# A change to a kernel

A Trainium2 kernel in raw Bass. Each change is traced through the code before it is run; then its result is given, and at the end why.

## The inputs

The reference program's inputs, by name, type and shape:

~~~text
x: float32 [32, 100, 256]
ctx_1024: float32 [32, 361, 256]
mask_1x1xSxS2_fk1: float32 [1, 1, 100, 361]
L0_xattn_WQ: float32 [16, 256, 64]
L0_xattn_WK: float32 [16, 256, 64]
L0_xattn_WV: float32 [16, 256, 64]
L0_xattn_WO: float32 [1024, 256]
L0_ffn_W1: float32 [1024, 256]
L0_ffn_b1: float32 [1024]
L0_ffn_W2: float32 [256, 1024]
L0_ffn_b2: float32 [256]
~~~

## The kernel

This version passes the check below. Parts that the changes do not touch are left out, as marked.

~~~python
import numpy as np
import concourse.bass as bass
from concourse import mybir
F32 = mybir.dt.float32
F32R = mybir.dt.float32r
BF16 = mybir.dt.bfloat16
F16 = mybir.dt.float16
ALU = mybir.AluOpType
ACT = mybir.ActivationFunctionType
AX = mybir.AxisListType
RMAX = bass.bass_isa.ReduceOp.max
P = 128
B, T, D = 32, 100, 256
S = 361
H, DK = 16, 64
HD = H * DK
F = 1024
KD = D // P
NP_ = H // 2
NM = HD // P
NF = F // P
SE = S + 1
ST = 3
SP = ST * P
TB = 4
NB = B // TB
TW = TB * T
EPS = 1e-5
MAGIC = 1.5 * 2.0 ** 23
NEG = -3.0e38
CUT = 10
HT = H // 2
SV = S - (ST - 1) * P
CREDIT = 16
LN_STEPS = 7
RP = 4
JOBS = {("K", n): 2 * n - 1.8 for n in range(NP_ - 1)}
JOBS |= {("K", 7): 11.2, ("V", 0): -0.9, ("V", 1): 0.3, ("V", 2): 1.1, ("V", 3): 3.8, ("V", 4): 5.1, ("V", 5): 8.6,
         ("AT", 0): 13.1, ("WO", 0): 14.3, ("AT", 1): 21.1, ("WO", 1): 23.1}
def turn(events, part, in_last={}):
    if part == "last":
        events = events | in_last
    steps = sorted((t + H * (t < CUT), kind, n, int(t < CUT)) for (kind, n), t in events.items())
    assert all(CUT <= t < CUT + H for t, *_ in steps)
    keep = {"first": (1,), "whole": (0, 1), "last": (0,)}[part]
    return [(kind, n, later) for _, kind, n, later in steps if later in keep]
def with_heads(events, **lags):
    return events | {(kind, i): i + lag for kind, lag in lags.items() for i in range(H)}
def after_jobs(kinds, lags):
    return {(kind, n): t + lags[kind] for (kind, n), t in JOBS.items() if kind in kinds}
PE_STEPS = with_heads(JOBS, QK=0.0, T=3.4, PV=4.6)
ACT_STEPS = with_heads(after_jobs("K V AT".split(), {"K": 0.6, "V": 0.8, "AT": 0.4}), EXP=0.7, PH=1.2)
ACT_STEPS |= {("VM", n): JOBS["V", n] + 1.5 for n in range(2 * ST)}
ACT_STEPS |= {("C", 0): -4.1, ("C", 1): -4.05, ("Q", 0): -3.9, ("Q", 1): 0.9}
DVE_STEPS = with_heads(after_jobs("K V AT WO".split(), {"K": 0.9, "V": 1.2, "AT": 0.7, "WO": 0.85}), MAX=0.4, PT=3.7)
DVE_STEPS |= {("PL", i): i + 1.8 for i in range(0, H, 2)}
DVE_STEPS |= {("NORM", j): 2 * j + 1 + 5.0 for j in range(NP_)}
DVE_STEPS |= {("LN", n): 24.1 + 0.2 * n + 0.3 * (n > 2) for n in range(LN_STEPS)}
POOL_STEPS = {("PL", i): i + 1.8 for i in range(1, H, 2)} | {("VL", n): JOBS["V", n] + 1.9 for n in range(2 * ST)}
POOL_STEPS |= {("C", 0): -4.0, ("C", 1): -3.95, ("Q", 0): -3.8, ("Q", 1): 1.0}
POOL_STEPS |= {("RSTD", 0): 24.9}
LAST_DVE = {("WMAX", n): 11.5 + n for n in range(4)} | {("WSCALE", 0): 16.2} | {("WQ", n): 17.0 + n for n in range(4)}
LAST_ACT = {("WQ", n): 18.0 + n for n in range(4)}
LAST_POOL = {("WMAX", 0): 15.2}
S1, INV1, LO1, HI1, S2, INV2, LO2, HI2, TMP, ZP = range(10)
SW, INVW = 10, 12
def build(nc, x, ctxT, mask, wq, wk, wv, wo, w1T, b1, w2T, b2, out):
    base = (nc.sbuf_base + 31) // 32 * 32
    top = nc.sbuf_usable_end
    cursor = [base]
    def place(name, shape, dt, at=None):
        size = {F32: 4, F32R: 4, BF16: 2, F16: 2}[dt]
        n = size
        for d in shape[1:]:
            n *= d
        if at is None:
            at = cursor[0]
            cursor[0] = (at + n + 31) // 32 * 32
            assert cursor[0] <= top, (name, cursor[0], top)
        return nc.alloc_sbuf_tensor_at(name, shape, dt, offset=at)
# ... lines 81 to 100 left out
    sc = place("sc", [P, 16], F32)
    b1c = place("b1c", [P, NF], F32)
    negmagic = place("negmagic", [P, 1], F32)
# ... lines 104 to 131 left out
    p_h = place("p_h", [P, RP, SP], F16)
    p_l = place("p_l", [P, RP, SP], F16)
    pT = place("pT", [P, 2, 2 * ST, P], F16)
# ... lines 135 to 145 left out
    xb2 = place("xb2", [P, B, D], F32)
    yq_at = cursor[0]
    yq = place("yq", [P, B, D], BF16)
    yT = place("yT", [P, KD, B * T], BF16)
    hq = place("hq", [P, 2, NF, TW], BF16, at=yq_at)
    o_sb = place("o_sb", [P, 4, D], F32)
    hrange = place("hrange", [P, 2, NB], F32)
    hid = q_all[:, :].rearrange("p (c m t) -> p c m t", c=NB, m=NF)
    bank = [nc.alloc_psum_tensor(f"bank{n}", [P, 512], F32) for n in range(4)]
    proj = [bank[0], bank[1]]
    score = [bank[2], bank[3]]
    tp = [nc.alloc_psum_tensor(f"tp{n}", [P, 1024], F16) for n in range(2)]
    tpb = [tp[n][:, :].bitcast(BF16) for n in range(2)]
    obank = [nc.alloc_psum_tensor(f"ob{n}", [P, 512], F32) for n in range(2)]
    sem = nc.alloc_semaphore
# ... lines 161 to 167 left out
    s_xt, s_xth, s_xtl = sem("s_xt"), sem("s_xth"), sem("s_xtl")
    s_qp, s_qe = sem("s_qp"), [sem("s_qe0"), sem("s_qe1")]
    s_tick = sem("s_tick")
    s_zero, s_mb = sem("s_zero"), sem("s_mb")
# ... lines 172 to 174 left out
    s_kp, s_kh, s_k = sem("s_kp"), sem("s_kh"), sem("s_k")
    s_vp, s_vh, s_vr = sem("s_vp"), sem("s_vh"), sem("s_vr")
    s_vm, s_v = sem("s_vm"), sem("s_v")
    s_qk, s_max, s_exp, s_ph = sem("s_qk"), sem("s_max"), sem("s_exp"), sem("s_ph")
    s_pl = [sem("s_pl0"), sem("s_pl1")]
    s_t, s_pt, s_pv = sem("s_t"), sem("s_pt"), sem("s_pv")
    s_ri, s_nrm = sem("s_ri"), sem("s_nrm")
    s_ap, s_ah, s_at = sem("s_ap"), sem("s_ah"), sem("s_at")
    s_wp, s_x1, s_bs = sem("s_wp"), sem("s_x1"), sem("s_bs")
    s_w12 = [sem("s_w1"), sem("s_w2")]
    s_b12 = sem("s_b12")
    s_rl, s_xb = sem("s_rl"), sem("s_xb")
    s_wm, s_war, s_ws, s_wn, s_ln = sem("s_wm"), sem("s_war"), sem("s_ws"), sem("s_wn"), sem("s_ln")
    s_rd, s_ar, s_dve = sem("s_rd"), sem("s_ar"), sem("s_dve")
    s_wq1, s_ya, s_ha, s_yc, s_yq, s_yt, s_yT = sem("s_wq1"), sem("s_ya"), sem("s_ha"), sem("s_yc"), sem("s_yq"), sem("s_yt"), sem("s_yT")
    s_f1, s_ge, s_hr, s_hc, s_hq = sem("s_f1"), sem("s_ge"), sem("s_hr"), sem("s_hc"), sem("s_hq")
    s_f2, s_o = sem("s_f2"), sem("s_o")
    s_out = [sem(f"s_out{n}") for n in range(4)]
    def split3(eng, dst, lhs, rhs, first=True, final=True):
        (lh, ll), (rh, rl) = lhs, rhs
        eng.matmul(dst, lh, rh, start=first, stop=False)
        eng.matmul(dst, lh, rl, start=False, stop=False)
        return eng.matmul(dst, ll, rh, start=False, stop=final)
    def wait(eng, s, n):
        eng.wait_ge(s, n + CREDIT)
    def wait_alone(eng, s, n):
        wait(eng, s, n)
        eng.sem_inc(s_tick, 1)
    def chain(eng, s):
        count = [0]
        def link(ins):
            count[0] += 1
            ins.then_inc(s, 1)
            eng.wait_ge(s, count[0])
        return link
    def phase1_over(eng):
        wait(eng, s_qe[0], NB * NM // 2)
        wait(eng, s_qe[1], NB * NM // 2)
    def start(eng, sems):
        for s in sems:
            eng.sem_inc(s, CREDIT)
    def bank_of(part):
        order = [(kind, n) for kind, n, _ in turn(JOBS, part)]
        assert part == "last" or len(order) % 2 == 0
        return {key: proj[g % 2] for g, key in enumerate(order)}
    def halves(w1, w2):
        return [w[:, h * w.shape[1] // 2:(h + 1) * w.shape[1] // 2, :] for w in (w1, w2) for h in range(2)]
    def rows_of(n):
        return SV if n % ST == ST - 1 else P
    def low_p(eng, a, n):
        wait_alone(eng, s_ph, H * a + n + 1)
        eng.tensor_tensor(p_l[0:T, n % RP, 0:S], prob[0:T, n % RP, :], p_h[0:T, n % RP, 0:S],
                          ALU.subtract).then_inc(s_pl[n % 2], 1)
    def wait_low_p(eng, a, n):
        wait(eng, s_pl[n % 2], HT * a + n // 2 + 1)
    def x1_slot(b):
        return q_all[0:T, b * NM * T:b * NM * T + D] if isinstance(b, int) else \
            q_all[:, :].rearrange("p (b n) -> p b n", b=B)[0:T, b, 0:D]
    def yn_slot(a):
        return q_all[0:T, a * NM * T + D:a * NM * T + 2 * D] if isinstance(a, int) else \
            q_all[:, :].rearrange("p (b n) -> p b n", b=B)[0:T, a, D:2 * D]
    def yn_block(c):
        return q_all[:, :].rearrange("p (b n) -> p b n", b=B)[0:T, bass.ds(c * TB, TB), D:2 * D]
    def ln_finish(link, eng):
        me, ve, mo, vo = (stats[0:T, :, n] for n in (1, 2, 4, 5))
        link(eng.tensor_tensor(lnt[0:T, 0, :], me, mo, ALU.add))
        link(eng.tensor_tensor(lnt[0:T, 1, :], me, mo, ALU.subtract))
        link(eng.tensor_tensor(lnt[0:T, 2, :], ve, vo, ALU.add))
        link(eng.tensor_scalar(mean[0:T, :], lnt[0:T, 0, :], 0.5, None, ALU.mult))
        link(eng.tensor_tensor(lnt[0:T, 3, :], lnt[0:T, 1, :], lnt[0:T, 1, :], ALU.mult))
        link(eng.tensor_scalar(lnt[0:T, 3, :], lnt[0:T, 3, :], 0.25, EPS, ALU.mult, ALU.add))
        return eng.scalar_tensor_tensor(out=var[0:T, :], in0=lnt[0:T, 2, :], scalar=1.0 / D,
                                        in1=lnt[0:T, 3, :], op0=ALU.mult, op1=ALU.add)
# ... lines 248 to 250 left out
    def _(sp):
        def load_w(n, w):
            sp.dma_start(raws[n].rearrange("p (c n) -> p c n", c=KD),
                         w.rearrange("(c p) n -> p c n", p=P)).then_inc(s_wraw[n], 16)
        load_w(0, wq)
        for n in range(TB):
            sp.dma_start(xs[0:T, n * NB:(n + 1) * NB, :],
                         x[n * NB:(n + 1) * NB].rearrange("b t d -> t b d")).then_inc(s_x[n], 16)
        load_w(1, wk)
        load_w(2, wv)
        sp.dma_start(raws[3].rearrange("p (c n) -> p c n", c=NM),
                     wo.rearrange("(c p) n -> p c n", p=P)).then_inc(s_wraw[3], 16)
        sp.wait_ge(s_xn, NB)
        sp.dma_start(ctx_raw[:, :, :], ctxT[0].rearrange("(c p) s -> p c s", p=P)).then_inc(s_ctx, 16)
        phase1_over(sp)
        sp.dma_start(mask_b[0:T, :], mask).then_inc(s_msk, 16)
        with sp.Fori(0, B - 1) as b:
            wait(sp, s_q, 2 * (b + 1))
            sp.dma_start(x1_slot(b), x[b]).then_inc(s_xr, 16)
            wait(sp, s_c, KD * (b + 1))
            sp.dma_start(ctx_raw[:, :, :], ctxT[b + 1].rearrange("(c p) s -> p c s", p=P)).then_inc(s_ctx, 16)
        wait(sp, s_q, 2 * B)
        sp.dma_start(x1_slot(B - 1), x[B - 1]).then_inc(s_xr, 16)
        wait(sp, s_vp, 2 * ST * B)
        sp.dma_start(w1r[:, :, :], w1T.rearrange("(c p) n -> p c n", p=P)).then_inc(s_w12[0], 16)
        sp.dma_start(w2r[:, :, :], w2T.rearrange("(c p) n -> p c n", p=P)).then_inc(s_w12[1], 16)
        sp.dma_start(b1c[:, :], b1).then_inc(s_b12, 16)
        wait(sp, s_kp, NP_ * B)
        sp.dma_start(b2r[0:T, :], b2).then_inc(s_b12, 16)
        for n in range(4):
            sp.sem_inc(s_out[n], CREDIT)
        with sp.Fori(0, B - 3, 4) as b:
            for n in range(4):
                wait(sp, s_o, b + n + 1)
                sp.dma_start(out[b + n], o_sb[0:T, n, :]).then_inc(s_out[n], 16)
        for n in range(4):
            wait(sp, s_out[n], 16 * (B // 4))
    @block.gpsimd
    def _(pool):
        for m in (ident, ident16, identb):
            pool.memset(m[:, :], 0.0).then_inc(s_id0, 1)
        pool.memset(negmagic[:, :], -MAGIC).then_inc(s_id0, 1)
        for m in (red, wmax):
            pool.memset(m[:, :, :] if m is red else m[:, :], NEG).then_inc(s_id0, 1)
        pool.memset(mhalf[:, :], -0.5).then_inc(s_id0, 1)
        pool.wait_ge(s_id0, 7)
# ... lines 297 to 299 left out
        def low_w(n, hi, lo):
            pool.wait_ge(s_whi, n + 1)
            pool.tensor_tensor(lo[:, :, :].rearrange("p c n -> p (c n)"), raws[n],
                               hi[:, :, :].rearrange("p c n -> p (c n)").bitcast(F32), ALU.subtract).then_inc(s_wlo, 1)
        low_w(0, wq_h, wq_l)
        pool.wait_ge(s_st, B + 7)
        for bs in (slice(0, 2 * TB), slice(2 * TB, B)):
            pool.tensor_tensor(rstd[0:T, bs], var[0:T, bs], mhalf[0:T, bs], ALU.pow).then_inc(s_rs, 1)
        low_w(1, wk_h, wk_l)
        low_w(2, wv_h, wv_l)
        low_w(3, wo_h, wo_l)
        phase1_over(pool)
        start(pool, (s_rl, s_zero, s_c, s_q, s_v, s_pl[1]))
        for m in (ctx_h, ctx_l):
            pool.memset(m[:, :, S:SE].bitcast(F32), 0.0).then_inc(s_zero, 1)
        for m in (p_h, p_l, pT):
            pool.memset(m[:, :, :] if m is not pT else m[:, :, :, :], 0.0).then_inc(s_zero, 1)
        def pool_turn(b, part):
            for kind, n, later in turn(POOL_STEPS, part, LAST_POOL):
                a = b + later
                if kind == "C":
                    wait_alone(pool, s_ch, KD * a + n + 1)
                    pool.tensor_tensor(ctx_l[:, n, 0:S], ctx_raw[:, n, :], ctx_h[:, n, 0:S].bitcast(F32),
                                       ALU.subtract).then_inc(s_c, 1)
                elif kind == "Q":
                    ms = slice(n * NM // 2, (n + 1) * NM // 2)
                    wait_alone(pool, s_qh, 2 * a + n + 1)
                    pool.tensor_tensor(q_l[:, ms, :], q_slot[:, a, ms, :], q_h[:, ms, :].bitcast(F32),
                                       ALU.subtract).then_inc(s_q, 1)
                elif kind == "VL":
                    wait_alone(pool, s_vm, 2 * ST * a + n + 1)
                    pool.tensor_tensor(v3[n // ST][0:rows_of(n), n % ST, 2, :], v_rest[0:rows_of(n), n % 2, :],
                                       v3[n // ST][0:rows_of(n), n % ST, 1, :], ALU.subtract).then_inc(s_v, 1)
                elif kind == "PL":
                    low_p(pool, a, n)
                elif kind == "RSTD":
                    wait_alone(pool, s_ln, LN_STEPS * a + 3)
                    pool.tensor_tensor(row[0:T, 9:10], row[0:T, 8:9], mhalf[0:T, 0:1], ALU.pow).then_inc(s_rl, 1)
                else:
                    pool.wait_ge(s_wm, 4)
                    pool.partition_all_reduce(wglob[:, :], wmax[:, :], P, RMAX).then_inc(s_war, 1)
        pool_turn(-1, "first")
        with pool.Fori(0, B - 1) as b:
            pool_turn(b, "whole")
        pool_turn(B - 1, "last")
        pool.wait_ge(s_b12, 32)
        wait(pool, s_x1, 2 * B)
        def add_b2(b):
            pool.tensor_tensor(xb2[0:T, b, :], x1_slot(b), b2r[0:T, :], ALU.add).then_inc(s_xb, 1)
        for b in range(2):
            add_b2(b)
        pool.wait_ge(s_rd, 1)
        pool.partition_all_reduce(glob[:, 0, :], red[:, 0, :], P, RMAX).then_inc(s_ar, 1)
        with pool.Fori(2, B) as b:
            add_b2(b)
        pool.wait_ge(s_rd, 2)
        pool.partition_all_reduce(glob[:, 1, :], red[:, 1, :], P, RMAX).then_inc(s_ar, 1)
    @block.scalar
    def _(act):
        start(act, (s_qe[0], s_ge, s_yq))
        for n, hi in enumerate((wq_h, wk_h, wv_h, wo_h)):
            act.wait_ge(s_wraw[n], 16)
            act.activation(hi[:, :, :].rearrange("p c n -> p (c n)"), raws[n], ACT.Copy).then_inc(s_whi, 1)
        def x_high(c, par):
            for k in range(KD):
                act.wait_ge(s_xt, KD * c + k + 1)
                act.activation(xnT_h[:, par, k, :], score[k][:, 0:TW], ACT.Copy).then_inc(s_xth, 1)
        def q_out(c, m):
            act.wait_ge(s_qp, NM * c + m + 1)
            act.activation(q_slot[:, bass.ds(c * TB, TB), m, :], proj[0][:, 0:TW].rearrange("p (b t) -> p b t", b=TB),
                           ACT.Copy, scale=DK ** -0.5).then_inc(s_qe[0], 1)
        def q_chunk(c, par, more=True):
            q_out(c, 0)
            q_out(c, 2)
            if more:
                x_high(c + 1, 1 - par)
            q_out(c, 4)
            q_out(c, 6)
        x_high(0, 0)
        with act.Fori(0, NB - 3, 2) as c:
            q_chunk(c, 0)
            q_chunk(c + 1, 1)
        act.wait_ge(s_wlo, 4)
        q_chunk(NB - 2, 0)
        q_chunk(NB - 1, 1, False)
        phase1_over(act)
        start(act, (s_kh, s_vh, s_ah, s_exp, s_ph, s_ch, s_qh, s_vm))
        wait(act, s_zero, 5)
        def act_turn(b, part):
            banks = bank_of(part)
            for kind, n, later in turn(ACT_STEPS, part, LAST_ACT):
                a, ps = b + later, banks.get((kind, n))
                if kind == "EXP":
                    wait(act, s_max, H * a + n + 1)
                    act.activation(prob[0:T, n % RP, :], prob[0:T, n % RP, :], ACT.Exp, bias=nmax[0:T, n:n + 1],
                                   scale=-1.0, accum_out=sums[0:T, n:n + 1]).then_inc(s_exp, 1)
                elif kind == "PH":
                    wait(act, s_exp, H * a + n + 1)
                    wait(act, s_t, H * a + n + 1 - RP)
                    act.activation(p_h[0:T, n % RP, 0:S], prob[0:T, n % RP, :], ACT.Copy).then_inc(s_ph, 1)
                elif kind == "K":
                    wait(act, s_kp, NP_ * a + n + 1)
                    wait(act, s_qk, H * a + 2 * n - 2)
                    act.activation(k_h[:, n % 2, :], ps[:, 0:SE], ACT.Copy).then_inc(s_kh, 1)
                elif kind == "V":
                    wait(act, s_vp, 2 * ST * a + n + 1)
                    wait(act, s_pv, H * a + HT * (n // ST - 1))
                    act.activation(v3[n // ST][0:rows_of(n), n % ST, 0, :], ps[0:rows_of(n), :],
                                   ACT.Copy).then_inc(s_vh, 1)
                elif kind == "VM":
                    wait(act, s_vr, 2 * ST * a + n + 1)
                    act.activation(v3[n // ST][0:rows_of(n), n % ST, 1, :], v_rest[0:rows_of(n), n % 2, :],
                                   ACT.Copy).then_inc(s_vm, 1)
                elif kind == "AT":
                    wait(act, s_ap, 2 * a + n + 1)
                    wait(act, s_wp, 2 * a + n - 1)
                    act.activation(attT_h[:, 4 * n:4 * n + 4, :], ps[:, 0:4 * T].rearrange("p (m t) -> p m t", m=4),
                                   ACT.Copy).then_inc(s_ah, 1)
                elif kind == "C":
                    act.wait_ge(s_ctx, 16 * (a + 1))
                    wait(act, s_kp, NP_ * a)
                    wait(act, s_vp, 2 * ST * a)
                    act.activation(ctx_h[:, n, 0:S], ctx_raw[:, n, :], ACT.Copy).then_inc(s_ch, 1)
                elif kind == "WQ":
                    wait(act, s_kp, NP_ * B)
                    act.wait_ge(s_wn, n + 1)
                    act.activation(halves(w1q, w2q)[n], halves(w1r, w2r)[n], ACT.Identity,
                                   bias=negmagic[:, :]).then_inc(s_yq, 1)
                elif kind == "Q":
                    ms = slice(n * NM // 2, (n + 1) * NM // 2)
                    wait(act, s_qk, H * a + HT * (n - 1))
                    act.activation(q_h[:, ms, :], q_slot[:, a, ms, :], ACT.Copy).then_inc(s_qh, 1)
        act_turn(-1, "first")
        with act.Fori(0, B - 1) as b:
            act_turn(b, "whole")
        act_turn(B - 1, "last")
        def y_int(c):
            act.wait_ge(s_yc, c + 1)
            act.activation(yq[0:T, bass.ds(c * TB, TB), :], yn_block(c), ACT.Identity,
                           bias=negmagic[0:T, :]).then_inc(s_yq, 1)
        def gelus(c):
            act.wait_ge(s_xb, TB * (c + 1))
            for m in range(NF):
                act.wait_ge(s_f1, c * NF + m + 1)
                act.activation(hid[:, c, m, :], bank[m % 4][:, 0:TW], ACT.Gelu, bias=b1c[:, m:m + 1],
                               scale=sc[:, S1:S1 + 1]).then_inc(s_ge, 1)
        y_int(0)
        y_int(1)
        with act.Fori(0, NB - 3, 2) as c:
            for n in range(2):
                gelus(c + n)
                y_int(c + n + 2)
        gelus(NB - 2)
        gelus(NB - 1)
        with act.Fori(0, NB - 1, 2) as c:
            for par in range(2):
                act.wait_ge(s_hc, c + par + 1)
                wait(act, s_f2, (c + par - 1) * TB)
                act.activation(hq[:, par, :, :], hid[:, c + par, :, :], ACT.Identity,
                               bias=negmagic[:, :]).then_inc(s_hq, 1)
    @block.vector
    def _(dve):
        start(dve, (s_qe[1], s_xtl))
        for n in range(TB):
            dve.wait_ge(s_x[n], 16)
            for b in range(n * NB, (n + 1) * NB):
                dve.bn_stats(stats[0:T, b, :], xs[0:T, b, :]).then_inc(s_st, 1)
        dve.wait_ge(s_st, B)
        done = [B]
        def link(ins):
            done[0] += 1
            ins.then_inc(s_st, 1)
            dve.wait_ge(s_st, done[0])
        link(ln_finish(link, dve))
        def norm_x(c, par):
            for i in range(TB):
                ins = dve.tensor_scalar(xn[0:T, par, i, :], xs[0:T, c * TB + i, :], mean[0:T, bass.ds(c * TB + i, 1)],
                                        rstd[0:T, bass.ds(c * TB + i, 1)], ALU.subtract, ALU.mult)
            ins.then_inc(s_xn, 1)
        def x_low(c, par):
            for k in range(KD):
                dve.wait_ge(s_xth, KD * c + k + 1)
                dve.tensor_tensor(xnT_l[:, par, k, :], score[k][:, 0:TW], xnT_h[:, par, k, :].bitcast(F32),
                                  ALU.subtract).then_inc(s_xtl, 1)
        def q_out(c, m):
            dve.wait_ge(s_qp, NM * c + m + 1)
            dve.tensor_scalar(q_slot[:, bass.ds(c * TB, TB), m, :],
                              proj[1][:, 0:TW].rearrange("p (b t) -> p b t", b=TB),
                              DK ** -0.5, None, ALU.mult).then_inc(s_qe[1], 1)
        def q_chunk(c, par, more=2):
            q_out(c, 1)
            q_out(c, 3)
            if more:
                x_low(c + 1, 1 - par)
            q_out(c, 5)
            if more == 2:
                norm_x(c + 2, par)
            q_out(c, 7)
# ... lines 498 to 511 left out
        dve.wait_ge(s_msk, 16)
        dve.tensor_scalar(mask_b[0:T, :], mask_b[0:T, :], -1.0e9, None, ALU.mult).then_inc(s_mb, 1)
        wait(dve, s_zero, 5)
        dve.wait_ge(s_mb, 1)
        def col(n, w=1):
            return sc[:, n:n + w]
        def dve_turn(b, part):
            banks = bank_of(part)
            for kind, n, later in turn(DVE_STEPS, part, LAST_DVE):
                a, ps = b + later, banks.get((kind, n))
                if kind == "MAX":
                    wait_low_p(dve, a, n - RP)
                    wait_alone(dve, s_qk, H * a + n + 1)
                    dve.tensor_tensor_reduce(prob[0:T, n % RP, :], score[n % 2][0:T, 0:S], mask_b[0:T, :],
                                             -1.0, 3.0e38, ALU.add, ALU.min, nmax[0:T, n:n + 1]).then_inc(s_max, 1)
                elif kind == "PL":
                    low_p(dve, a, n)
                elif kind == "PT":
                    wait(dve, s_t, H * a + n + 1)
                    wait(dve, s_pv, H * a + n - 1)
                    dve.tensor_copy(pT[:, n % 2, :, 0:T],
                                    tp[n % 2][:, 0:2 * ST * T].rearrange("p (s t) -> p s t", s=2 * ST)).then_inc(s_pt, 1)
                elif kind == "NORM":
                    wait(dve, s_pv, H * a + 2 * n + 2)
                    dve.reciprocal(rinv[0:T, 2 * n:2 * n + 2], sums[0:T, 2 * n:2 * n + 2]).then_inc(s_ri, 1)
                    wait(dve, s_ri, NP_ * a + n + 1)
                    dve.tensor_tensor(att[0:T, n * P:(n + 1) * P].rearrange("p (h d) -> p h d", h=2),
                                      obank[n % 2][0:T, 0:P].rearrange("p (h d) -> p h d", h=2),
                                      rinv[0:T, 2 * n:2 * n + 2].unsqueeze(2).broadcast_to([T, 2, DK]),
                                      ALU.mult).then_inc(s_nrm, 1)
                elif kind == "K":
                    wait(dve, s_kh, NP_ * a + n + 1)
# ... lines 544 to 554 left out
                elif kind == "WO":
                    wait(dve, s_wp, 2 * a + n + 1)
                    if n == 0:
                        dve.wait_ge(s_xr, 16 * (a + 1))
                    else:
                        wait(dve, s_x1, 2 * a + 1)
                    dve.tensor_tensor(x1_slot(a), ps[0:T, 0:D], x1_slot(a), ALU.add).then_inc(s_x1, 1)
                elif kind == "LN":
                    ln_step(n, a)
# ... lines 564 to 574 left out
                elif kind == "WQ":
                    w, inv = halves(w1r, w2r)[n], col(INVW + n // 2)
                    dve.tensor_scalar(w, w, inv, MAGIC, ALU.mult, ALU.add).then_inc(s_wq1, 1)
                    dve.wait_ge(s_wq1, n + 1)
                    dve.tensor_scalar(w, w, MAGIC - 127.0, MAGIC + 127.0, ALU.max, ALU.min).then_inc(s_wn, 1)
        def ln_step(n, a):
# ... lines 581 to 590 left out
            elif n == 3:
                wait(dve, s_rl, a + 1)
                ins = dve.tensor_scalar(yn_slot(a), x1_slot(a), row[0:T, 6:7], row[0:T, 9:10], ALU.subtract, ALU.mult)
            elif n == 4:
                ins = dve.tensor_reduce(row[0:T, 10:11], yn_slot(a), AX.X, ALU.max)
            elif n == 5:
                ins = dve.tensor_reduce(row[0:T, 11:12], yn_slot(a), AX.X, ALU.min, negate=True)
            else:
                ins = dve.tensor_tensor(red[0:T, 0, :], red[0:T, 0, :], row[0:T, 10:12], ALU.max)
            ins.then_inc(s_ln, 1)
        dve_turn(-1, "first")
        with dve.Fori(0, B - 1) as b:
            dve_turn(b, "whole")
        dve_turn(B - 1, "last")
        start(dve, (s_yT, s_o))
        link = chain(dve, s_dve)
        wait(dve, s_ln, LN_STEPS * B)
        dve.sem_inc(s_rd, 1)
        dve.wait_ge(s_ar, 1)
        def quant_scalars(g, inv, lo, hi):
            link(dve.tensor_tensor(col(TMP), glob[:, g, 0:1], glob[:, g, 1:2], ALU.add))
            link(dve.tensor_scalar(col(TMP), col(TMP), 1.0 / 255.0, 1e-8, ALU.mult, ALU.max))
            link(dve.reciprocal(col(inv), col(TMP)))
            link(dve.tensor_tensor(col(ZP), glob[:, g, 1:2], col(inv), ALU.mult))
            link(dve.tensor_scalar(col(ZP), col(ZP), MAGIC, MAGIC, ALU.add, ALU.subtract))
            link(dve.tensor_scalar(col(ZP), col(ZP), -128.0, -128.0, ALU.add, ALU.max))
            link(dve.tensor_scalar(col(ZP), col(ZP), 127.0, -1.0, ALU.min, ALU.mult))
            link(dve.tensor_scalar(col(lo), col(ZP), -128.0, MAGIC, ALU.add, ALU.add))
            link(dve.tensor_scalar(col(hi), col(ZP), 127.0, MAGIC, ALU.add, ALU.add))
        quant_scalars(0, INV1, LO1, HI1)
        def quantise_y(c):
            y = yn_block(c)
            dve.tensor_scalar(y, y, sc[0:T, INV1:INV1 + 1], MAGIC, ALU.mult, ALU.add).then_inc(s_ya, 1)
            dve.wait_ge(s_ya, c + 1)
            dve.tensor_scalar(y, y, sc[0:T, LO1:LO1 + 1], sc[0:T, HI1:HI1 + 1], ALU.max, ALU.min).then_inc(s_yc, 1)
        def y_out(c, par):
            dve.wait_ge(s_yt, c + 1)
            dve.tensor_copy(yT[:, :, bass.ds(c * TW, TW)],
                            tpb[par][:, 0:KD * TW].rearrange("p (k t) -> p k t", k=KD)).then_inc(s_yT, 1)
        quantise_y(0)
        link(dve.tensor_tensor(col(S1), col(TMP), col(SW), ALU.mult))
        quantise_y(1)
        with dve.Fori(0, NB - 3, 2) as c:
            for n in range(2):
                y_out(c + n, n)
                quantise_y(c + n + 2)
        y_out(NB - 2, 0)
        y_out(NB - 1, 1)
        with dve.Fori(0, NB) as c:
            wait(dve, s_ge, (c + 1) * NF)
            for n, op in enumerate((ALU.max, ALU.min)):
                dve.tensor_reduce(hrange[:, n, bass.ds(c, 1)], hid[:, c, :, :], AX.XY, op).then_inc(s_hr, 1)
        dve.wait_ge(s_hr, 2 * NB)
        link(dve.tensor_reduce(red[:, 1, 0:1], hrange[:, 0, :], AX.X, ALU.max))
        dve.tensor_reduce(red[:, 1, 1:2], hrange[:, 1, :], AX.X, ALU.min, negate=True).then_inc(s_rd, 1)
        dve.wait_ge(s_ar, 2)
        quant_scalars(1, INV2, LO2, HI2)
        link(dve.tensor_tensor(col(S2), col(TMP), col(SW + 1), ALU.mult))
        def quantise(c):
            h = hid[:, c, :, :]
            dve.tensor_scalar(h, h, col(INV2), MAGIC, ALU.mult, ALU.add).then_inc(s_ha, 1)
            dve.wait_ge(s_ha, c + 1)
            dve.tensor_scalar(h, h, col(LO2), col(HI2), ALU.max, ALU.min).then_inc(s_hc, 1)
        def outputs(c):
            for i in range(TB):
                wait(dve, s_f2, c * TB + i + 1)
                wait(dve, s_out[i], 16 * c)
                dve.scalar_tensor_tensor(out=o_sb[0:T, i, :], in0=bank[i][0:T, 0:D], scalar=sc[0:T, S2:S2 + 1],
                                         in1=xb2[0:T, c * TB + i, :], op0=ALU.mult, op1=ALU.add).then_inc(s_o, 1)
        dve.wait_ge(s_xb, B)
        quantise(0)
        quantise(1)
        with dve.Fori(0, NB - 2) as c:
            quantise(c + 2)
            outputs(c)
        outputs(NB - 2)
        outputs(NB - 1)
    @block.tensor
    def _(pe):
        pe.wait_ge(s_id, 3)
        def x_transposes(c, par):
            pe.wait_ge(s_xn, c + 1)
            wait(pe, s_xtl, KD * c)
            for k in range(KD):
                for i in range(TB):
                    ins = pe.transpose(score[k][:, i * T:(i + 1) * T], xn[0:T, par, i, k * P:(k + 1) * P],
                                       ident[0:T, 0:T])
                ins.then_inc(s_xt, 1)
        def q_chunk(c, par, more=True):
            wait(pe, s_xtl, KD * (c + 1))
            for m in range(NM):
                if m == NM // 2 and more:
                    x_transposes(c + 1, 1 - par)
                wait(pe, s_qe[m % 2], NM // 2 * c + m // 2)
                for k in range(KD):
                    ms = slice(m * P, (m + 1) * P)
                    ins = split3(pe, proj[m % 2][:, 0:TW], (wq_h[:, k, ms], wq_l[:, k, ms]),
                                 (xnT_h[:, par, k, :], xnT_l[:, par, k, :]), k == 0, k == KD - 1)
                ins.then_inc(s_qp, 1)
        x_transposes(0, 0)
        pe.wait_ge(s_wlo, 1)
        with pe.Fori(0, NB - 3, 2) as c:
            q_chunk(c, 0)
            q_chunk(c + 1, 1)
        q_chunk(NB - 2, 0)
        q_chunk(NB - 1, 1, False)
        phase1_over(pe)
        start(pe, (s_kp, s_vp, s_ap, s_wp, s_qk, s_t, s_pv))
        def bank_read(kind, n, a):
            if kind == "K":
                wait(pe, s_k, NP_ * a + n + 1)
            elif kind == "V":
                wait(pe, s_vr, 2 * ST * a + n + 1)
            else:
                wait(pe, s_at if kind == "AT" else s_x1, 2 * a + n + 1)
        def pe_turn(b, part):
            jobs, banks = turn(JOBS, part), bank_of(part)
            before = [(kind, n, later - 1) for kind, n, later in turn(JOBS, "whole")[-2:]]
            for kind, n, later in turn(PE_STEPS, part):
                a, ps = b + later, banks.get((kind, n))
                if ps is not None:
                    g = jobs.index((kind, n, later))
                    if g >= 2 or part != "first":
                        had = (before + jobs)[g]
                        bank_read(had[0], had[1], b + had[2])
                if kind == "K":
# ... lines 717 to 719 left out
                    for k in range(KD):
                        ins = split3(pe, ps[:, 0:SE], (wk_h[:, k, ms], wk_l[:, k, ms]),
                                     (ctx_h[:, k, :], ctx_l[:, k, :]), k == 0, k == KD - 1)
                    ins.then_inc(s_kp, 1)
                elif kind == "V":
                    at = n % ST * P
                    hs = slice(n // ST * HD // 2, (n // ST + 1) * HD // 2)
                    for k in range(KD):
                        ins = split3(pe, ps[0:rows_of(n), :],
                                     (ctx_h[:, k, at:at + rows_of(n)], ctx_l[:, k, at:at + rows_of(n)]),
                                     (wv_h[:, k, hs], wv_l[:, k, hs]), k == 0, k == KD - 1)
                    ins.then_inc(s_vp, 1)
                elif kind == "QK":
                    j, rows = n // 2, slice(n % 2 * DK, (n % 2 + 1) * DK)
# ... lines 734 to 738 left out
                    split3(pe, score[n % 2][0:T, 0:SE], (q_h[rows, j, :], q_l[rows, j, :]),
                           (k_h[rows, j % 2, :], k_l[rows, j % 2, :])).then_inc(s_qk, 1)
                elif kind == "T":
                    wait_low_p(pe, a, n)
                    wait(pe, s_pt, H * a + n - 1)
                    for part_, src in enumerate((p_h, p_l)):
                        for st in range(ST):
                            at = (part_ * ST + st) * T
                            ins = pe.transpose(tp[n % 2][:, at:at + T], src[0:T, n % RP, st * P:(st + 1) * P],
                                               ident16[0:T, 0:T])
                    ins.then_inc(s_t, 1)
                elif kind == "PV":
                    j, half = n // 2, n // HT
# ... lines 752 to 758 left out
                    for t, (st, part_, v) in enumerate(terms):
                        r = rows_of(st)
                        ins = pe.matmul(obank[j % 2][:, n % 2 * DK:(n % 2 + 1) * DK], pT[0:r, n % 2, part_ * ST + st, :],
                                        v3[half][0:r, st, v, cols], start=t == 0, stop=t == len(terms) - 1)
                    ins.then_inc(s_pv, 1)
                elif kind == "AT":
                    wait(pe, s_nrm, NP_ * a + 4 * (n + 1))
                    for i in range(4):
                        ins = pe.transpose(ps[:, i * T:(i + 1) * T], att[0:T, (4 * n + i) * P:(4 * n + i + 1) * P],
                                           ident[0:T, 0:T])
                    ins.then_inc(s_ap, 1)
                elif kind == "WO":
                    wait(pe, s_at, 2 * a + n + 1)
                    for m in range(4 * n, 4 * n + 4):
                        ins = split3(pe, ps[0:T, 0:D], (attT_h[:, m, :], attT_l[:, m, :]),
                                     (wo_h[:, m, :], wo_l[:, m, :]), m == 4 * n, m == 4 * n + 3)
                    ins.then_inc(s_wp, 1)
            if part == "first":
                for had in jobs[-2:]:
# ... lines 778 to 782 left out
        start(pe, (s_f2,))
        def y_transposes(c, par):
            wait(pe, s_yq, 4 + c + 1)
            wait(pe, s_yT, c - 1)
            for k in range(KD):
                for i in range(TB):
                    ins = pe.transpose(tpb[par][:, (k * TB + i) * T:(k * TB + i + 1) * T],
                                       yq[0:T, c * TB + i, k * P:(k + 1) * P], identb[0:T, 0:T])
            ins.then_inc(s_yt, 1)
        def ffn1(c):
            wait(pe, s_yT, c + 1)
            for m in range(NF):
                wait(pe, s_ge, NF * c + m - 3)
                for k in range(KD):
                    ins = pe.matmul(bank[m % 4][:, 0:TW], w1q[:, k, m * P:(m + 1) * P],
                                    yT[:, k, bass.ds(c * TW, TW)], start=k == 0, stop=k == KD - 1)
                ins.then_inc(s_f1, 1)
        y_transposes(0, 0)
        y_transposes(1, 1)
        with pe.Fori(0, NB - 3, 2) as c:
            for n in range(2):
                ffn1(c + n)
                y_transposes(c + n + 2, n)
        ffn1(NB - 2)
        ffn1(NB - 1)
        with pe.Fori(0, NB - 1, 2) as c:
            for par in range(2):
                pe.wait_ge(s_hq, c + par + 1)
                for i in range(TB):
                    wait(pe, s_o, (c + par - 1) * TB + i + 1)
                    for m in range(NF):
                        ins = pe.matmul(bank[i][0:T, 0:D], hq[:, par, m, i * T:(i + 1) * T], w2q[:, m, :],
                                        start=m == 0, stop=m == NF - 1)
                    ins.then_inc(s_f2, 1)
    block_cm.__exit__(None, None, None)
def kernel(x, ctx_1024, mask_1x1xSxS2_fk1, L0_xattn_WQ, L0_xattn_WK, L0_xattn_WV, L0_xattn_WO,
           L0_ffn_W1, L0_ffn_b1, L0_ffn_W2, L0_ffn_b2):
    import concourse.bacc as bacc
    from concourse.bass_utils import run_bass_kernel_spmd
    c = np.ascontiguousarray
# ... lines 823 to 837 left out
    ins = [nc.dram_tensor(n, a.shape, F32, kind="ExternalInput").ap() for n, a in arrays.items()]
    out = nc.dram_tensor("out", (B, T, D), F32, kind="ExternalOutput").ap()
# ... lines 840 to 843 left out
~~~

## The check

Each version is built for the chip and then run in the instruction-level simulator with its race detector on. The run must end, and the outputs must be finite and agree with the reference within bounds. A version can fail by a data race, a semaphore race, a deadlock, NaN or inf, wrong values, a read of memory that it has not written, or a refusal by the build. The simulator fills memory that was never written with NaN and refuses most reads of bytes that still belong to an earlier tile.

## Change 1, to the kernel above

~~~diff
--- before.py
+++ after.py
@@ -42,12 +42,15 @@
         events = events | in_last
     steps = sorted((t + H * (t < CUT), kind, n, int(t < CUT)) for (kind, n), t in events.items())
     assert all(CUT <= t < CUT + H for t, *_ in steps)
+    if part == "first" and events in (ACT_STEPS, POOL_STEPS):
+        assert [s[1] for s in steps if s[3]][EARLY] == ["C", "C", "Q"]
     keep = {"first": (1,), "whole": (0, 1), "last": (0,)}[part]
     return [(kind, n, later) for _, kind, n, later in steps if later in keep]
 def with_heads(events, **lags):
     return events | {(kind, i): i + lag for kind, lag in lags.items() for i in range(H)}
 def after_jobs(kinds, lags):
     return {(kind, n): t + lags[kind] for (kind, n), t in JOBS.items() if kind in kinds}
+EARLY, LATER = slice(0, 3), slice(3, None)
 PE_STEPS = with_heads(JOBS, QK=0.0, T=3.4, PV=4.6)
 ACT_STEPS = with_heads(after_jobs("K V AT".split(), {"K": 0.6, "V": 0.8, "AT": 0.4}), EXP=0.7, PH=1.2)
 ACT_STEPS |= {("VM", n): JOBS["V", n] + 1.5 for n in range(2 * ST)}
@@ -187,8 +190,10 @@
     s_wm, s_war, s_ws, s_wn, s_ln = sem("s_wm"), sem("s_war"), sem("s_ws"), sem("s_wn"), sem("s_ln")
     s_rd, s_ar, s_dve = sem("s_rd"), sem("s_ar"), sem("s_dve")
     s_wq1, s_ya, s_ha, s_yc, s_yq, s_yt, s_yT = sem("s_wq1"), sem("s_ya"), sem("s_ha"), sem("s_yc"), sem("s_yq"), sem("s_yt"), sem("s_yT")
-    s_f1, s_ge, s_hr, s_hc, s_hq = sem("s_f1"), sem("s_ge"), sem("s_hr"), sem("s_hc"), sem("s_hq")
-    s_f2, s_o = sem("s_f2"), sem("s_o")
+    s_hr = sem("s_hr")
+    s_f1, s_ge, s_hc, s_hq = sem("s_f1"), sem("s_ge"), sem("s_hc"), sem("s_hq")
+    s_f2, s_os = sem("s_f2"), sem("s_os")
+    s_o = [sem(f"s_o{n}") for n in range(4)]
     s_out = [sem(f"s_out{n}") for n in range(4)]
     def split3(eng, dst, lhs, rhs, first=True, final=True):
         (lh, ll), (rh, rl) = lhs, rhs
@@ -279,10 +284,10 @@
         sp.dma_start(b2r[0:T, :], b2).then_inc(s_b12, 16)
         for n in range(4):
             sp.sem_inc(s_out[n], CREDIT)
-        with sp.Fori(0, B - 3, 4) as b:
-            for n in range(4):
-                wait(sp, s_o, b + n + 1)
-                sp.dma_start(out[b + n], o_sb[0:T, n, :]).then_inc(s_out[n], 16)
+        with sp.Fori(0, NB) as c:
+            for n in range(TB):
+                wait(sp, s_o[n], c + 1)
+                sp.dma_start(out[c * TB + n], o_sb[0:T, n, :]).then_inc(s_out[n], 16)
         for n in range(4):
             wait(sp, s_out[n], 16 * (B // 4))
     @block.gpsimd
@@ -308,14 +313,12 @@
         low_w(1, wk_h, wk_l)
         low_w(2, wv_h, wv_l)
         low_w(3, wo_h, wo_l)
-        phase1_over(pool)
         start(pool, (s_rl, s_zero, s_c, s_q, s_v, s_pl[1]))
+        pool.wait_ge(s_xt, KD * NB)
         for m in (ctx_h, ctx_l):
             pool.memset(m[:, :, S:SE].bitcast(F32), 0.0).then_inc(s_zero, 1)
-        for m in (p_h, p_l, pT):
-            pool.memset(m[:, :, :] if m is not pT else m[:, :, :, :], 0.0).then_inc(s_zero, 1)
-        def pool_turn(b, part):
-            for kind, n, later in turn(POOL_STEPS, part, LAST_POOL):
+        def pool_turn(b, part, steps=slice(None)):
+            for kind, n, later in turn(POOL_STEPS, part, LAST_POOL)[steps]:
                 a = b + later
                 if kind == "C":
                     wait_alone(pool, s_ch, KD * a + n + 1)
@@ -338,7 +341,11 @@
                 else:
                     pool.wait_ge(s_wm, 4)
                     pool.partition_all_reduce(wglob[:, :], wmax[:, :], P, RMAX).then_inc(s_war, 1)
-        pool_turn(-1, "first")
+        pool_turn(-1, "first", EARLY)
+        phase1_over(pool)
+        for m in (p_h[:, :, S:SP], p_l[:, :, S:SP], pT[:, :, :, T:P]):
+            pool.memset(m, 0.0).then_inc(s_zero, 1)
+        pool_turn(-1, "first", LATER)
         with pool.Fori(0, B - 1) as b:
             pool_turn(b, "whole")
         pool_turn(B - 1, "last")
@@ -354,9 +361,14 @@
             add_b2(b)
         pool.wait_ge(s_rd, 2)
         pool.partition_all_reduce(glob[:, 1, :], red[:, 1, :], P, RMAX).then_inc(s_ar, 1)
+        start(pool, s_o[1:])
+        with pool.Fori(0, NB) as c:
+            for i in range(1, TB):
+                wait_alone(pool, s_os, (TB - 1) * c + i)
+                pool.tensor_tensor(o_sb[0:T, i, :], o_sb[0:T, i, :], xb2[0:T, c * TB + i, :], ALU.add).then_inc(s_o[i], 1)
     @block.scalar
     def _(act):
-        start(act, (s_qe[0], s_ge, s_yq))
+        start(act, (s_qe[0], s_ge, s_yq, s_yT))
         for n, hi in enumerate((wq_h, wk_h, wv_h, wo_h)):
             act.wait_ge(s_wraw[n], 16)
             act.activation(hi[:, :, :].rearrange("p c n -> p (c n)"), raws[n], ACT.Copy).then_inc(s_whi, 1)
@@ -381,13 +393,10 @@
             q_chunk(c + 1, 1)
         act.wait_ge(s_wlo, 4)
         q_chunk(NB - 2, 0)
-        q_chunk(NB - 1, 1, False)
-        phase1_over(act)
         start(act, (s_kh, s_vh, s_ah, s_exp, s_ph, s_ch, s_qh, s_vm))
-        wait(act, s_zero, 5)
-        def act_turn(b, part):
+        def act_turn(b, part, steps=slice(None)):
             banks = bank_of(part)
-            for kind, n, later in turn(ACT_STEPS, part, LAST_ACT):
+            for kind, n, later in turn(ACT_STEPS, part, LAST_ACT)[steps]:
                 a, ps = b + later, banks.get((kind, n))
                 if kind == "EXP":
                     wait(act, s_max, H * a + n + 1)
@@ -429,7 +438,13 @@
                     ms = slice(n * NM // 2, (n + 1) * NM // 2)
                     wait(act, s_qk, H * a + HT * (n - 1))
                     act.activation(q_h[:, ms, :], q_slot[:, a, ms, :], ACT.Copy).then_inc(s_qh, 1)
-        act_turn(-1, "first")
+        act.wait_ge(s_xt, KD * NB)
+        wait(act, s_zero, 2)
+        act_turn(-1, "first", EARLY)
+        q_chunk(NB - 1, 1, False)
+        phase1_over(act)
+        wait(act, s_zero, 5)
+        act_turn(-1, "first", LATER)
         with act.Fori(0, B - 1) as b:
             act_turn(b, "whole")
         act_turn(B - 1, "last")
@@ -443,20 +458,39 @@
                 act.wait_ge(s_f1, c * NF + m + 1)
                 act.activation(hid[:, c, m, :], bank[m % 4][:, 0:TW], ACT.Gelu, bias=b1c[:, m:m + 1],
                                scale=sc[:, S1:S1 + 1]).then_inc(s_ge, 1)
+        def y_out(c, par):
+            act.wait_ge(s_yt, c + 1)
+            act.activation(yT[:, :, bass.ds(c * TW, TW)],
+                           tpb[par][:, 0:KD * TW].rearrange("p (k t) -> p k t", k=KD), ACT.Copy).then_inc(s_yT, 1)
         y_int(0)
         y_int(1)
+        y_out(0, 0)
+        y_out(1, 1)
         with act.Fori(0, NB - 3, 2) as c:
             for n in range(2):
+                y_int(c + n + 2)
                 gelus(c + n)
-                y_int(c + n + 2)
+                y_out(c + n + 2, n)
         gelus(NB - 2)
         gelus(NB - 1)
-        with act.Fori(0, NB - 1, 2) as c:
-            for par in range(2):
-                act.wait_ge(s_hc, c + par + 1)
-                wait(act, s_f2, (c + par - 1) * TB)
-                act.activation(hq[:, par, :, :], hid[:, c + par, :, :], ACT.Identity,
-                               bias=negmagic[:, :]).then_inc(s_hq, 1)
+        start(act, (s_os,))
+        def h_int(c, par):
+            act.wait_ge(s_hc, c + 1)
+            wait(act, s_f2, (c - 1) * TB)
+            act.activation(hq[:, par, :, :], hid[:, c, :, :], ACT.Identity, bias=negmagic[:, :]).then_inc(s_hq, 1)
+        def scaled(c):
+            for i in range(1, TB):
+                wait(act, s_f2, c * TB + i + 1)
+                wait(act, s_out[i], 16 * c)
+                act.activation(o_sb[0:T, i, :], bank[i][0:T, 0:D], ACT.Identity, scale=sc[0:T, S2:S2 + 1]).then_inc(s_os, 1)
+        h_int(0, 0)
+        with act.Fori(0, NB - 3, 2) as c:
+            for n in range(2):
+                h_int(c + n + 1, 1 - n)
+                scaled(c + n)
+        h_int(NB - 1, 1)
+        scaled(NB - 2)
+        scaled(NB - 1)
     @block.vector
     def _(dve):
         start(dve, (s_qe[1], s_xtl))
@@ -602,7 +636,7 @@
         with dve.Fori(0, B - 1) as b:
             dve_turn(b, "whole")
         dve_turn(B - 1, "last")
-        start(dve, (s_yT, s_o))
+        start(dve, (s_o[0],))
         link = chain(dve, s_dve)
         wait(dve, s_ln, LN_STEPS * B)
         dve.sem_inc(s_rd, 1)
@@ -623,19 +657,11 @@
             dve.tensor_scalar(y, y, sc[0:T, INV1:INV1 + 1], MAGIC, ALU.mult, ALU.add).then_inc(s_ya, 1)
             dve.wait_ge(s_ya, c + 1)
             dve.tensor_scalar(y, y, sc[0:T, LO1:LO1 + 1], sc[0:T, HI1:HI1 + 1], ALU.max, ALU.min).then_inc(s_yc, 1)
-        def y_out(c, par):
-            dve.wait_ge(s_yt, c + 1)
-            dve.tensor_copy(yT[:, :, bass.ds(c * TW, TW)],
-                            tpb[par][:, 0:KD * TW].rearrange("p (k t) -> p k t", k=KD)).then_inc(s_yT, 1)
         quantise_y(0)
         link(dve.tensor_tensor(col(S1), col(TMP), col(SW), ALU.mult))
         quantise_y(1)
-        with dve.Fori(0, NB - 3, 2) as c:
-            for n in range(2):
-                y_out(c + n, n)
-                quantise_y(c + n + 2)
-        y_out(NB - 2, 0)
-        y_out(NB - 1, 1)
+        with dve.Fori(2, NB) as c:
+            quantise_y(c)
         with dve.Fori(0, NB) as c:
             wait(dve, s_ge, (c + 1) * NF)
             for n, op in enumerate((ALU.max, ALU.min)):
@@ -651,22 +677,22 @@
             dve.tensor_scalar(h, h, col(INV2), MAGIC, ALU.mult, ALU.add).then_inc(s_ha, 1)
             dve.wait_ge(s_ha, c + 1)
             dve.tensor_scalar(h, h, col(LO2), col(HI2), ALU.max, ALU.min).then_inc(s_hc, 1)
-        def outputs(c):
-            for i in range(TB):
-                wait(dve, s_f2, c * TB + i + 1)
-                wait(dve, s_out[i], 16 * c)
-                dve.scalar_tensor_tensor(out=o_sb[0:T, i, :], in0=bank[i][0:T, 0:D], scalar=sc[0:T, S2:S2 + 1],
-                                         in1=xb2[0:T, c * TB + i, :], op0=ALU.mult, op1=ALU.add).then_inc(s_o, 1)
+        def first_out(c):
+            wait(dve, s_f2, c * TB + 1)
+            wait(dve, s_out[0], 16 * c)
+            dve.scalar_tensor_tensor(out=o_sb[0:T, 0, :], in0=bank[0][0:T, 0:D], scalar=sc[0:T, S2:S2 + 1],
+                                     in1=xb2[0:T, c * TB, :], op0=ALU.mult, op1=ALU.add).then_inc(s_o[0], 1)
         dve.wait_ge(s_xb, B)
         quantise(0)
         quantise(1)
         with dve.Fori(0, NB - 2) as c:
             quantise(c + 2)
-            outputs(c)
-        outputs(NB - 2)
-        outputs(NB - 1)
+            first_out(c)
+        first_out(NB - 2)
+        first_out(NB - 1)
     @block.tensor
     def _(pe):
+        start(pe, (s_kp, s_vp, s_ap, s_wp, s_qk, s_t, s_pv))
         pe.wait_ge(s_id, 3)
         def x_transposes(c, par):
             pe.wait_ge(s_xn, c + 1)
@@ -695,7 +721,6 @@
         q_chunk(NB - 2, 0)
         q_chunk(NB - 1, 1, False)
         phase1_over(pe)
-        start(pe, (s_kp, s_vp, s_ap, s_wp, s_qk, s_t, s_pv))
         def bank_read(kind, n, a):
             if kind == "K":
                 wait(pe, s_k, NP_ * a + n + 1)
@@ -809,7 +834,10 @@
             for par in range(2):
                 pe.wait_ge(s_hq, c + par + 1)
                 for i in range(TB):
-                    wait(pe, s_o, (c + par - 1) * TB + i + 1)
+                    if i:
+                        wait(pe, s_os, (TB - 1) * (c + par - 1) + i)
+                    else:
+                        wait(pe, s_o[0], c + par)
                     for m in range(NF):
                         ins = pe.matmul(bank[i][0:T, 0:D], hq[:, par, m, i * T:(i + 1) * T], w2q[:, m, :],
                                         start=m == 0, stop=m == NF - 1)
~~~

### Trace

1. The hunks in the diff's order.
- `turn` gains an assert on the first three early steps. `EARLY` and `LATER` are slices.
- `s_o` becomes four semaphores and `s_os` is new.
- sp's output loop runs over c and n with `s_o[n]`.
- pool: `phase1_over` moves later. Pool waits for `s_xt`, memsets the ctx pad columns, runs EARLY, then memsets only the pads of `p_h`, `p_l` and `pT`. A final loop adds `xb2` into `o_sb[1..3]`.
- act: starts `s_yT`, runs EARLY before the last q chunk, takes over `y_out`, and gains `h_int` and `scaled` over banks 1..3.
- dve: loses `y_out` and keeps output 0 in `first_out`.
- pe: its starts move to the top, and the bank waits split between `s_o[0]` and `s_os`.

2. Does the assert hold? Steps with t<10 get +16.
- ACT: C 11.9, C 11.95, Q 12.1, then K0 at -1.8+0.6+16=14.8.
- POOL: C 12.0, 12.05, Q 12.2, then Q1 and VL0 at 17.0.
- Both give C, C, Q. `EARLY` is bound before any call of `turn`. It closes.

3. Can act's early part hang? Act stands after `q_chunk(6)`.
- `act.wait_ge(s_xt, 16)` is met by pe's `x_transposes(7)`, issued in pe's chunk 6.
- `wait(act, s_zero, 2)` needs 18. That is pool's 16 plus two memsets, which themselves wait only for `s_xt`.
- C waits for `s_ctx` 16. sp issues that load after `s_xn` 8, before its own `phase1_over`.
- `s_kp` and `s_vp` ≥16 come from pe's `start`, now its first instructions. `s_qk` ≥8 is met by the same call.
- Pool's EARLY waits on `s_ch` and `s_qh`, which act started beforehand.
- Nothing here needs chunk 7, so no cycle forms.

4. Is q_slot 0 complete when act's early Q reads heads 0..3?
- Odd m values are written by dve. Act's last `q_out(6,6)` waited for `s_qp` 55.
- For m=5 of chunk 6 pe had waited for `s_qe[1]` 26 above credit, so dve's four writes of chunk 0 are covered.
- Act's own even writes are covered through `s_qe[0]` in the same way. Pool inherits the order through `s_qh`.

5. May the early writes land on phase-1 bytes still in use?
- Pe's chunk 7 still reads `xnT_h`, `xnT_l`, `wq_h` and `wq_l`.
- The placements of ctx_h, ctx_l, q_h and q_l are left out. If they share only xs or xn, `s_xt` 16 closes it: the last transpose follows the last `norm_x`.
- The raws are finished by `s_wlo` 4. Sharing with xnT would race, but no printed line shows it. This stays a residual doubt.

6. Do the smaller memsets leave unwritten bytes?
- T reads `src[0:T, n % RP, ...]` across 384 columns. PH and PL write 0:361, and the memset writes 361:384.
- PT writes `pT[:, n % 2, :, 0:T]` on all 128 partitions, since each transpose outputs 128 rows. PV's remaining columns 100:128 are memset.
- Act and dve both wait for `s_zero` 5, and pe follows through `s_pl` and `s_pt`. F16 column 361 starts on an element boundary. No gap.

7. Does `y_out` on act keep its order?
- Act runs y_int 0, 1; y_out 0, 1; then y_int(2), gelus(0), y_out(2), and so on up to y_out(7).
- Pe runs transposes 0, 1, ffn1(0), transposes(2). Transposes(2) needs `s_yq` 7 above credit (4 WQ plus 3) and `s_yT` 1 above credit.
- y_int(2) precedes gelus(0), and gelus(0) waits only for ffn1(0). y_out(2) waits for `s_yt` 3. Middle trip c=2 and last trip c=4 have the same form.
- ffn1(c) needs `s_yT` c+1, already given. tp[par] is rewritten only after y_out(c-2).
- The read is bf16 from PSUM, which the Trainium skill's PSUM page allows for ScalarE. The values are integers up to 255 in magnitude, so the copy is exact.

8. Does dve running ahead in `quantise_y` meet hid? hid chunk c is 8*400=3200 elements, the bytes of four slots of 800. gelus(c) follows ffn1(c), which follows y_int(c) and `s_yc` c+1. `S1` is linked before quantise_y(1), and act's y_int(1) waits for that. Closed.

9. Is `h_int`/`scaled` indexed rightly?
- h_int(0,0); the trips c=0,2,4 give h_int 1..6 with scaled 0..5; then h_int 7, scaled 6, 7. Parity 1-n matches c+n+1 for even c.
- Reuse of hq[par] waits for `s_f2` (c-1)*4, meaning chunk c-2 is finished.
- hq lies over yq (12800 of 16384 bytes). Act has waited for `s_yt` 8, so yq's reads are over.

10. Banks in ffn2.
- Bank 0: pe's chunk c waits for `s_o[0]` c above credit, exactly c calls of first_out.
- Bank i: `s_os` 3(c-1)+i above credit. For c=1, i=1 that is the first scaled. For c=7, i=3 it is 21, the last of chunk 6. At c=0 the thresholds are 14..16, met by act's start.
- dve reads bank 0 and act reads 1..3, so the two reading engines never share one.
- h_int(c+1) is issued before scaled(c), so pe's next hq is not starved. dve's quantise(c+2) precedes first_out(c).

11. Is `o_sb` ordered?
- Act waits for `s_out[i]` 16c above credit, the previous DMA's full count. Pool waits for `s_os` 3c+i. sp waits for `s_o[i]` c+1.
- There is one DMA in flight per `s_out[i]`. Pool adds element by element, and its operands are all in SBUF.
- Pool reads the xb2 it wrote itself. The Trainium skill's GPSIMD page warns only of different cores' partitions, and here pool's wait for `s_rd` 2 follows dve's `s_ge`, which follows act's `s_xb` 32. The writes are complete.
- `S2` is linked before quantise(0), and act has waited for `s_hc`.

12. Is `scaled` legal? Identity takes a [T,1] SBUF scale and reads PSUM fp32. Its bias is left to the default, while every earlier Identity passes one. The Trainium skill describes bias as an immediate or a pointer. How the builder fills the default is not shown, and it is no printed fault.

13. Semaphore starts: every new counter has one incrementing engine, with its credit first in that engine's order. `s_tick` has no printed wait. For sp the last `s_out` target, 128 plus credit, matches eight trips.

14. No printed line yields a fault. The riskiest new access is act's early write of `ctx_h` and `q_h` during pe's chunk 7, closed by `act.wait_ge(s_xt, KD * NB)` as far as the placements allow. Next is the split bank reuse, closed by `wait(pe, s_os, (TB - 1) * (c + par - 1) + i)`. The forecast is a pass, with a race over hidden aliases as the main alternative.

Verdict before the run: it passes the check (chance of passing: 80 in 100).

### Result

The version passed the check.

## Why change 1 passed

A near version deadlocked:

~~~text
DeadlockException: Deadlock detected!
simulate(): machine quiescent with 43 timeline(s) still parked — deadlock:
  core 0 I-125: parked on SemWait { wait: SyncWait { sync_type: semaphore, id: 120, ant_name: Some("s_qe0"), wait_mode: sem_ge_imm, wait_value: Some(48), wait_reg: None }, receive_overhead_ns: 0 }
  core 0 I-1852: parked on SemWait { wait: SyncWait { sync_type: semaphore, id: 119, ant_name: Some("s_qp"), wait_mode: sem_ge_imm, wait_value: Some(60), wait_reg: None }, receive_overhead_ns: 7 }
[cut]
~~~

From that version to this one:

~~~diff
--- before.py
+++ after.py
@@ -693,4 +693,5 @@
     @block.tensor
     def _(pe):
+        start(pe, (s_kp, s_vp, s_ap, s_wp, s_qk, s_t, s_pv))
         pe.wait_ge(s_id, 3)
         def x_transposes(c, par):
@@ -721,5 +722,4 @@
         q_chunk(NB - 1, 1, False)
         phase1_over(pe)
-        start(pe, (s_kp, s_vp, s_ap, s_wp, s_qk, s_t, s_pv))
         def bank_read(kind, n, a):
             if kind == "K":
~~~

The place most easily broken is act's early preparation, which now stands before its last projection chunk. `act_turn(-1, "first", EARLY)` gives `a` = 0, and kind C runs `wait(act, s_kp, NP_ * a)` and `wait(act, s_vp, 2 * ST * a)`, each needing the credit of 16. `start(pe, ...)` now stands before `pe.wait_ge(s_id, 3)`, so pe gives those credits before any wait on act.

In the near version the same `start` stood behind `phase1_over(pe)`, which needs `s_qe0` at 16 + 32 = 48. Act parks in its early C step and never reaches `q_chunk(NB - 1, 1, False)`. `s_qe0` stays at 16 + 28 = 44, while pe needs 45 for block 2 of chunk 7, so `s_qp` stops at 58. The message fits: one wait is for `s_qe0` 48, the value in `phase1_over`, and another is for `s_qp` 60, dve's `q_out` of block 3 in chunk 7. The rest of the message is cut, so act's own parked wait is likely `s_kp` at 16, inferred from the code.

The deciding rule comes from the code: a starting credit must be issued before any wait that needs the engine waiting for it to get past that wait.

The trace in hindsight. The forecast was right. Step 3 decided it: it found the early waits on `s_kp` and `s_vp` and closed them with pe's `start`, "now its first instructions".

Step 4 is false in "heads 0..3": `ms` is blocks 0 to 3 of 128 rows, two heads of 64 each, so heads 0..7. Its ordering argument by block still holds.

Step 7 is false in "gelus(0) waits only for ffn1(0)": `gelus` first runs `act.wait_ge(s_xb, TB * (c + 1))`, so `gelus(0)` also needs four of pool's `add_b2` calls. Pool reaches the last two of them after `s_rd` 1, which dve gives before it quantises y, so no cycle forms.

Step 5 rested on left-out placements, and step 12 on an unseen default bias. The clean run settles both for the build and the simulator; a chip was not run.

To carry over. When work is moved ahead of the end of a phase, list every wait inside it, including those met by a starting credit alone, and check that the engine giving each credit does so before any wait that needs the moved engine to go on.
